# DLRM tower: main loop software-pipelined across tile pairs, PSUM ring bookkeeping rebuilt with one semaphore per kind of copy, group transposes done on 16-bit halves

A Trainium2 kernel in raw Bass, reviewed for correctness before it was run.

## The reference

~~~python
import numpy as np
import jax
import jax.numpy as jnp
def _softmax(x, axis=-1):
    return jax.nn.softmax(x, axis=axis)
def _gelu(x):
    return jax.nn.gelu(x, approximate=True)
def _silu(x):
    return jax.nn.silu(x)
def _sigmoid(x):
    return jax.nn.sigmoid(x)
def _layernorm(x, axis=-1, eps=1e-05):
    m = jnp.mean(x, axis=axis, keepdims=True)
    v = jnp.var(x, axis=axis, keepdims=True)
    return (x - m) / jnp.sqrt(v + eps)
def _scatter_add(tgt, idx, src, axis=0):
    return tgt.at[idx].add(src)
def _segment_sum(src, seg, n):
    return jax.ops.segment_sum(src, seg, n)
kernel_name = 'mk_dlrm_tower_d1_rec_r8_5e6451'
def setup_inputs(seed: int=0):
    np.random.seed(seed)
    _w = jnp.asarray
    def _rec_inputs():
        import jax
        import jax.numpy as jnp
        _tk = jax.random.key(seed)
        ids = jnp.stack([jax.random.randint(jax.random.fold_in(_tk, 200 + f), (2048,), 0, v, jnp.int32) for f, v in enumerate([1000, 12500, 12500, 125000, 1000, 12500, 1250, 1000, 12500, 1000, 1250, 1250, 12500, 12500, 1250, 12500, 1000, 1000, 12500, 1250, 1000, 1000, 1250, 1250, 1250, 1000])], axis=1)
        tbl_0 = 0.05 * jax.random.normal(jax.random.fold_in(_tk, 500 + 0), (1000, 128), jnp.float32)
        tbl_1 = 0.05 * jax.random.normal(jax.random.fold_in(_tk, 500 + 1), (12500, 128), jnp.float32)
        tbl_2 = 0.05 * jax.random.normal(jax.random.fold_in(_tk, 500 + 2), (12500, 128), jnp.float32)
        tbl_3 = 0.05 * jax.random.normal(jax.random.fold_in(_tk, 500 + 3), (125000, 128), jnp.float32)
        tbl_4 = 0.05 * jax.random.normal(jax.random.fold_in(_tk, 500 + 4), (1000, 128), jnp.float32)
        tbl_5 = 0.05 * jax.random.normal(jax.random.fold_in(_tk, 500 + 5), (12500, 128), jnp.float32)
        tbl_6 = 0.05 * jax.random.normal(jax.random.fold_in(_tk, 500 + 6), (1250, 128), jnp.float32)
        tbl_7 = 0.05 * jax.random.normal(jax.random.fold_in(_tk, 500 + 7), (1000, 128), jnp.float32)
        tbl_8 = 0.05 * jax.random.normal(jax.random.fold_in(_tk, 500 + 8), (12500, 128), jnp.float32)
        tbl_9 = 0.05 * jax.random.normal(jax.random.fold_in(_tk, 500 + 9), (1000, 128), jnp.float32)
        tbl_10 = 0.05 * jax.random.normal(jax.random.fold_in(_tk, 500 + 10), (1250, 128), jnp.float32)
        tbl_11 = 0.05 * jax.random.normal(jax.random.fold_in(_tk, 500 + 11), (1250, 128), jnp.float32)
        tbl_12 = 0.05 * jax.random.normal(jax.random.fold_in(_tk, 500 + 12), (12500, 128), jnp.float32)
        tbl_13 = 0.05 * jax.random.normal(jax.random.fold_in(_tk, 500 + 13), (12500, 128), jnp.float32)
        tbl_14 = 0.05 * jax.random.normal(jax.random.fold_in(_tk, 500 + 14), (1250, 128), jnp.float32)
        tbl_15 = 0.05 * jax.random.normal(jax.random.fold_in(_tk, 500 + 15), (12500, 128), jnp.float32)
        tbl_16 = 0.05 * jax.random.normal(jax.random.fold_in(_tk, 500 + 16), (1000, 128), jnp.float32)
        tbl_17 = 0.05 * jax.random.normal(jax.random.fold_in(_tk, 500 + 17), (1000, 128), jnp.float32)
        tbl_18 = 0.05 * jax.random.normal(jax.random.fold_in(_tk, 500 + 18), (12500, 128), jnp.float32)
        tbl_19 = 0.05 * jax.random.normal(jax.random.fold_in(_tk, 500 + 19), (1250, 128), jnp.float32)
        tbl_20 = 0.05 * jax.random.normal(jax.random.fold_in(_tk, 500 + 20), (1000, 128), jnp.float32)
        tbl_21 = 0.05 * jax.random.normal(jax.random.fold_in(_tk, 500 + 21), (1000, 128), jnp.float32)
        tbl_22 = 0.05 * jax.random.normal(jax.random.fold_in(_tk, 500 + 22), (1250, 128), jnp.float32)
        tbl_23 = 0.05 * jax.random.normal(jax.random.fold_in(_tk, 500 + 23), (1250, 128), jnp.float32)
        tbl_24 = 0.05 * jax.random.normal(jax.random.fold_in(_tk, 500 + 24), (1250, 128), jnp.float32)
        tbl_25 = 0.05 * jax.random.normal(jax.random.fold_in(_tk, 500 + 25), (1000, 128), jnp.float32)
        _rk = jax.random.fold_in(_tk, 7)
        r_bottom_output = -0.000520686 + 1.00062 * jax.random.normal(jax.random.fold_in(_rk, 101), (2048, 128), jnp.float32)
        W_top1 = 0.0456912 * jax.random.normal(jax.random.fold_in(_tk, 801), (479, 512), jnp.float32)
        W_top2 = 0.0441942 * jax.random.normal(jax.random.fold_in(_tk, 802), (512, 256), jnp.float32)
        W_top3 = 0.0625 * jax.random.normal(jax.random.fold_in(_tk, 803), (256, 1), jnp.float32)
        b_top1 = jnp.zeros((512,), jnp.float32)
        b_top2 = jnp.zeros((256,), jnp.float32)
        return (r_bottom_output, ids, tbl_0, tbl_1, tbl_2, tbl_3, tbl_4, tbl_5, tbl_6, tbl_7, tbl_8, tbl_9, tbl_10, tbl_11, tbl_12, tbl_13, tbl_14, tbl_15, tbl_16, tbl_17, tbl_18, tbl_19, tbl_20, tbl_21, tbl_22, tbl_23, tbl_24, tbl_25, W_top1, b_top1, W_top2, b_top2, W_top3)
    r_bottom_output, ids, tbl_0, tbl_1, tbl_2, tbl_3, tbl_4, tbl_5, tbl_6, tbl_7, tbl_8, tbl_9, tbl_10, tbl_11, tbl_12, tbl_13, tbl_14, tbl_15, tbl_16, tbl_17, tbl_18, tbl_19, tbl_20, tbl_21, tbl_22, tbl_23, tbl_24, tbl_25, W_top1, b_top1, W_top2, b_top2, W_top3 = _rec_inputs()
    def _L0_rec_setup():
        import jax, jax.numpy as jnp
        import numpy as np
        NUM_FEATURES = 27
        _TRIU_I, _TRIU_J = np.triu_indices(NUM_FEATURES, k=1)
        key = jax.random.key(seed)
        k1, k2 = jax.random.split(key)
        bottom_output = jax.random.normal(k1, (2048, 128), dtype=jnp.float32)
        embeddings = jax.random.normal(k2, (2048, 26, 128), dtype=jnp.float32)
        return {'bottom_output': bottom_output, 'embeddings': embeddings}
    _L0_rec_all = _L0_rec_setup()
    _L0_rec_in = {k: v for k, v in _L0_rec_all.items() if k in ()}
    del _L0_rec_all
    return {'r_bottom_output': r_bottom_output, 'ids': ids, 'tbl_0': tbl_0, 'tbl_1': tbl_1, 'tbl_2': tbl_2, 'tbl_3': tbl_3, 'tbl_4': tbl_4, 'tbl_5': tbl_5, 'tbl_6': tbl_6, 'tbl_7': tbl_7, 'tbl_8': tbl_8, 'tbl_9': tbl_9, 'tbl_10': tbl_10, 'tbl_11': tbl_11, 'tbl_12': tbl_12, 'tbl_13': tbl_13, 'tbl_14': tbl_14, 'tbl_15': tbl_15, 'tbl_16': tbl_16, 'tbl_17': tbl_17, 'tbl_18': tbl_18, 'tbl_19': tbl_19, 'tbl_20': tbl_20, 'tbl_21': tbl_21, 'tbl_22': tbl_22, 'tbl_23': tbl_23, 'tbl_24': tbl_24, 'tbl_25': tbl_25, 'W_top1': W_top1, 'b_top1': b_top1, 'W_top2': W_top2, 'b_top2': b_top2, 'W_top3': W_top3}
def reference(r_bottom_output, ids, tbl_0, tbl_1, tbl_2, tbl_3, tbl_4, tbl_5, tbl_6, tbl_7, tbl_8, tbl_9, tbl_10, tbl_11, tbl_12, tbl_13, tbl_14, tbl_15, tbl_16, tbl_17, tbl_18, tbl_19, tbl_20, tbl_21, tbl_22, tbl_23, tbl_24, tbl_25, W_top1, b_top1, W_top2, b_top2, W_top3):
    import jax
    import jax.numpy as jnp
    def _L0_rec_ref(bottom_output, embeddings):
        import jax, jax.numpy as jnp
        import numpy as np
        NUM_FEATURES = 27
        _TRIU_I, _TRIU_J = np.triu_indices(NUM_FEATURES, k=1)
        all_emb = jnp.concatenate([bottom_output[:, None, :], embeddings], axis=1)
        gram = jnp.einsum('bfd,bgd->bfg', all_emb, all_emb)
        return gram[:, _TRIU_I, _TRIU_J]
    e = jnp.stack([tbl_0[ids[:, 0]], tbl_1[ids[:, 1]], tbl_2[ids[:, 2]], tbl_3[ids[:, 3]], tbl_4[ids[:, 4]], tbl_5[ids[:, 5]], tbl_6[ids[:, 6]], tbl_7[ids[:, 7]], tbl_8[ids[:, 8]], tbl_9[ids[:, 9]], tbl_10[ids[:, 10]], tbl_11[ids[:, 11]], tbl_12[ids[:, 12]], tbl_13[ids[:, 13]], tbl_14[ids[:, 14]], tbl_15[ids[:, 15]], tbl_16[ids[:, 16]], tbl_17[ids[:, 17]], tbl_18[ids[:, 18]], tbl_19[ids[:, 19]], tbl_20[ids[:, 20]], tbl_21[ids[:, 21]], tbl_22[ids[:, 22]], tbl_23[ids[:, 23]], tbl_24[ids[:, 24]], tbl_25[ids[:, 25]]], axis=1)
    z = _L0_rec_ref(r_bottom_output, e)
    z = z.reshape(z.shape[0], -1)
    h = jnp.concatenate([z, r_bottom_output], axis=1)
    h = jnp.maximum(h @ W_top1 + b_top1, 0.0)
    h = jnp.maximum(h @ W_top2 + b_top2, 0.0)
    y = h @ W_top3
    return y
_drawn_inputs = setup_inputs
def setup_inputs(seed=0):
    import zlib
    import numpy as np
    out = dict(_drawn_inputs(seed))
    spreads = {'b_top1': (0.0, 0.1), 'b_top2': (0.0, 0.1)}
    factors = {}
    for name, (base, spread) in spreads.items():
        noise = np.random.default_rng([zlib.crc32(name.encode()), seed]).standard_normal(out[name].shape)
        drawn = base * np.exp(spread * noise) if base else spread * noise
        out[name] = jnp.asarray(drawn.astype(out[name].dtype))
    for name, factor in factors.items():
        out[name] = (out[name] * factor).astype(out[name].dtype)
    return out
~~~

## The kernel before

This version passed the check below.

~~~python
import concourse.bass as bass
from concourse import mybir
from contextlib import ExitStack
def dlrm_tower(nc, bottom, ids, ids_small, tables, small, w1, b1, w2, b2, w3, out):
    fp32 = mybir.dt.float32
    i32 = mybir.dt.int32
    i16 = mybir.dt.int16
    bf16 = mybir.dt.bfloat16
    ALU = mybir.AluOpType
    ACT = mybir.ActivationFunctionType
    B, D = bottom.shape
    NT = len(tables)
    NS = len(small)
    F = 1 + NT + NS
    P = 128
    TILES = B // P
    PAIRS = TILES // 2
    GF = 4
    GROUPS = (1 + NT + GF - 1) // GF
    FP = 32
    H = F // 2
    W = F + H
    Q = 32
    KT = 3
    KP = F * H // KT
    N1, N2 = w1.shape[1], w2.shape[1]
    C1, C2 = N1 // P, N2 // P
    NP = 2 * P
    PARTS = 3
    SC = 8
    SP = small[0].shape[0] // SC
    SU = (NS + 1) // 2
    SG = P // FP
    UG = 8
    UNITS = Q // UG
    RB = 4
    A, V = "scalar", "vector"
    GROUP_BY = [A, V, A, A, V, A, A][:GROUPS]
    SMALL_BY = [A, V, A, V][:SU]
    UNIT_BY = [A, V] * (UNITS // 2)
    USES = [(("small", u), SMALL_BY[u]) for u in range(SU)]
    USES += [(("group", 0, g), GROUP_BY[g]) for g in range(GROUPS)]
    USES += [(("group", 1, g), GROUP_BY[g]) for g in range(GROUPS)]
    USES += [(("z", 0), V), (("z", 1), V), (("h1", 0), A), (("h1", 1), A), (("h2",), A), (("y",), V)]
    NAMES = [name for name, _ in USES]
    BY = [by for _, by in USES]
    PER = {by: BY.count(by) for by in (A, V)}
    BANK = [n % RB for n in range(len(USES))]
    assert len(GROUP_BY) == GROUPS and F <= FP and C1 == 4 and C2 * NP == 512
    ctx = ExitStack()
    with ctx:
        def sb(name, shape, dt):
            return ctx.enter_context(nc.sbuf_tensor(name, shape, dt))
        def sem(name):
            return ctx.enter_context(nc.semaphore(name))
        ident = sb("ident", [P, P], fp32)
        idx = sb("idx", [P, 2, NT], i32)
        e = sb("e", [P, 2, 1 + NT, D], fp32)
        eT = sb("eT", [P, 2, P, FP], fp32)
        rT = sb("rT", [P, NP], fp32)
        parts = sb("parts", [SP, NS, PARTS, SC, D], bf16)
        row_of = sb("row_of", [SP, SC], fp32)
        row_of_i = sb("row_of_i", [SP, SC], i32)
        ids_b = sb("ids_b", [P, NS, NP], i32)
        ids_h = sb("ids_h", [P, NS, NP], i16)
        onehot = sb("onehot", [SP, SC, NS, NP], bf16)
        gr = sb("gr", [P, 2, Q, F], fp32)
        z = sb("z", [P, 2, Q, W], fp32)
        zc = sb("zc", [P, 2, F * H], fp32)
        zT = sb("zT", [KP, KT, NP], fp32)
        w1z = sb("w1z", [KP, KT, N1], fp32)
        w1r = sb("w1r", [D, N1], fp32)
        w2s = sb("w2s", [P, C1, N2], fp32)
        w3s = sb("w3s", [P, C2], fp32)
        b1s = sb("b1s", [P, C1], fp32)
        b2s = sb("b2s", [P, C2], fp32)
        h1 = sb("h1", [P, C1, NP], fp32)
        h2 = sb("h2", [P, C2, NP], fp32)
        y = sb("y", [1, B], fp32)
        ring = [ctx.enter_context(nc.psum_tensor(f"ring{i}", [P, 512], fp32)) for i in range(RB)]
        gram = [ctx.enter_context(nc.psum_tensor(f"gram{i}", [P, 2, 512], fp32)) for i in range(2)]
        s_ident0 = sem("ident_cleared")
        s_ident = sem("ident_ready")
        s_w = sem("weights_loaded")
        s_idx = [sem(f"idx_loaded{k}") for k in range(2)]
        s_r = [sem(f"bottom_loaded{k}") for k in range(2)]
        s_g = [[sem(f"gathered{k}_{g}") for g in range(GROUPS)] for k in range(2)]
        s_tr = sem("group_transposed")
        s_emptied = {A: sem("emptied_by_scalar"), V: sem("emptied_by_vector")}
        s_gram = sem("gram_done")
        s_z = sem("z_ready")
        s_iota = sem("rows_numbered")
        s_row_of = sem("row_of_ready")
        s_ids_b = sem("small_ids_loaded")
        s_ids_h = sem("small_ids_narrowed")
        s_onehot = sem("onehot_ready")
        s_tab = [sem(f"small_table_loaded{j}") for j in range(NS)]
        s_split = {A: sem("split_by_scalar"), V: sem("split_by_vector")}
        s_pad = sem("eT_padding_cleared")
        s_small = sem("small_summed")
        s_unit = {A: sem("unit_copied_by_scalar"), V: sem("unit_copied_by_vector")}
        s_zc = sem("pairs_packed")
        s_zp = sem("z_transposed")
        s_h1p = sem("h1_summed")
        s_h2p = sem("h2_summed")
        s_yp = sem("y_summed")
        s_out = sem("out_stored")
        s_tile_turn = sem("tile_turn")
        s_group_turn = sem("group_turn")
        def slots(g):
            return range(GF * g, min(GF * (g + 1), 1 + NT))
        def bank(name):
            return ring[BANK[NAMES.index(name)]]
        def emptied(i, use):
            by = BY[use]
            return i * PER[by] + (PER[by] + BY[:use + 1].count(by))
        def wait_copied(engine, i, *names):
            for by in (A, V):
                last = max((n for n in map(NAMES.index, names) if BY[n] == by), default=None)
                if last is not None:
                    engine.wait_ge(s_emptied[by], emptied(i, last))
        def z_pairs(k):
            flat = z[:, k, :, :].rearrange("p f w -> p (f w)")
            skew = flat[:, 0:(Q * W) // (W + 1) * (W + 1)].rearrange("p (f w) -> p f w", w=W + 1)
            return skew[:, 0:F, 1:H + 1]
        def group_copy(copy, k, g):
            n = len(slots(g))
            src = bank(("group", k, g))[:, 0:n * P].rearrange("p (f b) -> p b f", f=n)
            return copy(eT[:, k, :, GF * g:GF * g + n], src)
        def small_copy(copy, u):
            n = min(2, NS - 2 * u)
            f = 1 + NT + 2 * u
            src = bank(("small", u))[:, 0:n * NP].rearrange("p (f b) -> p b f", f=n)
            return copy(eT[:].rearrange("p k b f -> p (k b) f")[:, :, f:f + n], src)
        ids_t = ids.rearrange("(t p) f -> t p f", p=P)
        bottom_t = bottom.rearrange("(t p) d -> t p d", p=P)
        whole = eT[:].rearrange("p k b f -> p (k b f)")[0:SP, :].rearrange("p (j c d) -> p j c d", c=SC, d=D)
        block = ctx.enter_context(nc.Block())
        @block.sync
        def _(sp):
            def load_tile(t, k):
                sp.dma_start(idx[:, k, :], ids_t[t]).then_inc(s_idx[k], 16)
                sp.dma_start(e[:, k, 0, :], bottom_t[t]).then_inc(s_r[k], 16)
            def load_small_ids(i):
                src = ids_small[:, bass.ds(i * NP, NP)].rearrange("(o j) b -> o j b", o=1)
                sp.dma_start(ids_b[:], src.to_broadcast([P, NS, NP])).then_inc(s_ids_b, 16)
            load_tile(0, 0)
            load_tile(1, 1)
            load_small_ids(0)
            for j in range(NS):
                sp.dma_start(whole[:, j], small[j].rearrange("(p c) d -> p c d", c=SC)).then_inc(s_tab[j], 16)
            sp.dma_start(w1z[:], w1[0:KT * KP, :].rearrange("(m p) n -> p m n", p=KP)).then_inc(s_w, 16)
            sp.dma_start(w1r[:], w1[KT * KP:KT * KP + D, :]).then_inc(s_w, 16)
            sp.dma_start(w2s[:], w2.rearrange("(c p) n -> p c n", p=P)).then_inc(s_w, 16)
            with nc.allow_non_contiguous_dma(reason="small vectors"):
                sp.dma_start(w3s[:], w3.rearrange("(c p) o -> p (c o)", p=P)).then_inc(s_w, 16)
                sp.dma_start(b1s[:], b1.rearrange("(c p) -> p c", p=P)).then_inc(s_w, 16)
                sp.dma_start(b2s[:], b2.rearrange("(c p) -> p c", p=P)).then_inc(s_w, 16)
            sp.wait_ge(s_ids_h, 1)
            load_small_ids(1)
            with sp.Fori(1, PAIRS) as i:
                sp.wait_ge(s_ids_h, i + 1)
                sp.sem_inc(s_tile_turn, 1)
                load_small_ids(i + 1)
                for k in range(2):
                    sp.wait_ge(s_tr, (i - 1) * (2 * GROUPS) + (k + 1) * GROUPS)
                    sp.sem_inc(s_tile_turn, 1)
                    load_tile(i * 2 + k, k)
            wait_copied(sp, PAIRS - 1, ("y",))
            sp.dma_start(out.rearrange("b o -> o b"), y[:]).then_inc(s_out, 16)
            sp.wait_ge(s_out, 16)
        @block.gpsimd
        def _(pool):
            nc.gpsimd.memset(ident[:], 0.0).then_inc(s_ident0, 1)
            pool.wait_ge(s_ident0, 1)
            nc.gpsimd.affine_select(out=ident[:], in_=ident[:], compare_op=ALU.not_equal, fill=1.0,
                                    base=0, pattern=[[-1, P]], channel_multiplier=1).then_inc(s_ident, 1)
            nc.gpsimd.iota(row_of_i[:], pattern=[[1, SC]], base=0, channel_multiplier=SC).then_inc(s_iota, 1)
            def gathers(i, k, first):
                pool.wait_ge(s_idx[k], i * 16 + 16)
                pool.sem_inc(s_group_turn, 1)
                for g in range(GROUPS):
                    if not first:
                        pool.wait_ge(s_tr, (i - 1) * (2 * GROUPS) + (k * GROUPS + g + 1))
                        pool.sem_inc(s_group_turn, 1)
                    for s in slots(g):
                        if s:
                            nc.gpsimd.indirect_dma_start(
                                out=e[:, k, s, :], out_offset=None, in_=tables[s - 1],
                                in_offset=bass.IndirectOffsetOnAxis(ap=idx[:, k, s - 1:s], axis=0),
                            ).then_inc(s_g[k][g], 16)
            for k in range(2):
                gathers(0, k, True)
            with pool.Fori(1, PAIRS) as i:
                for k in range(2):
                    gathers(i, k, False)
        @block.tensor
        def _(pe):
            def take(i, name):
                n = NAMES.index(name)
                same = [m for m in range(len(USES)) if BANK[m] == BANK[n]]
                before = [m for m in same if m < n]
                if before:
                    pe.wait_ge(s_emptied[BY[before[-1]]], emptied(i, before[-1]))
                else:
                    pe.wait_ge(s_emptied[BY[same[-1]]], emptied(i, same[-1]) - PER[BY[same[-1]]])
                return bank(name)
            def small_tables(i):
                pe.wait_ge(s_onehot, i + 1)
                for u in range(SU):
                    dst = take(i, ("small", u))
                    for n in range(min(2, NS - 2 * u)):
                        j = 2 * u + n
                        for part in range(PARTS):
                            for c in range(SC):
                                last = nc.tensor.matmul(dst[:, n * NP:(n + 1) * NP], parts[:, j, part, c, :],
                                                        onehot[:, c, j, :], start=part == 0 and c == 0,
                                                        stop=part == PARTS - 1 and c == SC - 1)
                    last.then_inc(s_small, 1)
            def transposes(i, k):
                pe.wait_ge(s_r[k], i * 16 + 16)
                for g in range(GROUPS):
                    pe.wait_ge(s_g[k][g], (i + 1) * (16 * len([s for s in slots(g) if s])))
                    dst = take(i, ("group", k, g))
                    for n, s in enumerate(slots(g)):
                        last = nc.tensor.transpose(dst[:, n * P:(n + 1) * P], e[:, k, s, :], ident[:])
                    last.then_inc(s_tr, 1)
            def grams(i, k):
                wait_copied(pe, i, *[("small", u) for u in range(SU)], *[("group", k, g) for g in range(GROUPS)])
                for u in range(UNITS):
                    pe.wait_ge(s_unit[UNIT_BY[u]], i * UNITS + (k * UNITS // 2 + u // 2 + 1))
                    for n in range(UG):
                        v = eT[:, k, SG * (UG * u + n):SG * (UG * u + n + 1), :]
                        per = UG // 2
                        col = n % per * SG * F
                        last = nc.tensor.matmul(gram[u % 2][:, n // per, col:col + SG * F],
                                                v.rearrange("p s f -> p (s f)"), v[:, :, 0:F],
                                                start=True, stop=True, skip_group_check=True)
                    last.then_inc(s_gram, 1)
            def z_transposes(i, k):
                pe.wait_ge(s_zc, i * 2 + (k + 1))
                dst = take(i, ("z", k))
                for m in range(KT):
                    last = nc.tensor.transpose(dst[0:KP, m * P:(m + 1) * P], zc[:, k, m * KP:(m + 1) * KP], ident[:])
                last.then_inc(s_zp, 1)
            def mlp(i):
                wait_copied(pe, i, ("z", 0), ("z", 1))
                for u in range(2):
                    dst = take(i, ("h1", u))
                    for v in range(2):
                        c = 2 * u + v
                        o = dst[:, v * NP:(v + 1) * NP]
                        for m in range(KT):
                            nc.tensor.matmul(o, w1z[:, m, c * P:(c + 1) * P], zT[:, m, :],
                                             start=m == 0, stop=False)
                        last = nc.tensor.matmul(o, w1r[:, c * P:(c + 1) * P], rT[:], start=False, stop=True)
                    last.then_inc(s_h1p, 1)
                dst = take(i, ("h2",))
                wait_copied(pe, i, ("h1", 0), ("h1", 1))
                for v in range(C2):
                    for c in range(C1):
                        last = nc.tensor.matmul(dst[:, v * NP:(v + 1) * NP], w2s[:, c, v * P:(v + 1) * P],
                                                h1[:, c, :], start=c == 0, stop=c == C1 - 1)
                last.then_inc(s_h2p, 1)
                dst = take(i, ("y",))
                wait_copied(pe, i, ("h2",))
                for c in range(C2):
                    last = nc.tensor.matmul(dst[0:1, 0:NP], w3s[:, c:c + 1], h2[:, c, :],
                                            start=c == 0, stop=c == C2 - 1)
                last.then_inc(s_yp, 1)
            pe.wait_ge(s_ident, 1)
            pe.wait_ge(s_w, 16 * 6)
            pe.wait_ge(s_split[A], 2 * NS)
            pe.wait_ge(s_split[V], 2 * NS)
            pe.wait_ge(s_pad, 1)
            with pe.Fori(0, PAIRS) as i:
                small_tables(i)
                transposes(i, 0)
                grams(i, 0)
                transposes(i, 1)
                z_transposes(i, 0)
                grams(i, 1)
                z_transposes(i, 1)
                mlp(i)
        def copy_small(engine, copy, by, i):
            for u in range(SU):
                if SMALL_BY[u] == by:
                    engine.wait_ge(s_small, i * SU + (u + 1))
                    small_copy(copy, u).then_inc(s_emptied[by], 1)
        def copy_groups(engine, copy, by, i, k):
            for g in range(GROUPS):
                if GROUP_BY[g] == by:
                    engine.wait_ge(s_tr, i * (2 * GROUPS) + (k * GROUPS + g + 1))
                    if g == 0:
                        copy(rT[:, k * P:(k + 1) * P], bank(("group", k, g))[:, 0:P])
                    group_copy(copy, k, g).then_inc(s_emptied[by], 1)
        def copy_units(engine, copy, by, i, k):
            engine.wait_ge(s_z, i * 2 + (k + 1))
            for u in range(UNITS):
                if UNIT_BY[u] == by:
                    engine.wait_ge(s_gram, i * (2 * UNITS) + (k * UNITS + u + 1))
                    for s in range(SG):
                        rows = slice(FP * s, FP * (s + 1))
                        src = gram[u % 2][rows, :, 0:UG // 2 * SG * F].rearrange("p h (g w) -> p h g w", w=SG * F)
                        dst = gr[rows, k, UG * u:UG * (u + 1), :].rearrange("p (h g) f -> p h g f", h=2)
                        last = copy(dst, src[:, :, :, s * F:(s + 1) * F])
                    last.then_inc(s_unit[by], 1)
        @block.scalar
        def _(act):
            for j in range(NS):
                act.wait_ge(s_tab[j], 16)
                nc.scalar.copy(parts[:, j, 0], whole[:, j]).then_inc(s_split[A], 1)
            for j in range(NS):
                act.wait_ge(s_split[V], j + 1)
                nc.scalar.copy(parts[:, j, 1], whole[:, j]).then_inc(s_split[A], 1)
            act.wait_ge(s_w, 16 * 6)
            act.sem_inc(s_emptied[A], PER[A])
            act.sem_inc(s_unit[A], 1)
            def pack(i, k):
                act.wait_ge(s_z, i * 2 + (k + 3))
                nc.scalar.copy(zc[:, k, :].rearrange("p (f o) -> p f o", f=F), z_pairs(k)).then_inc(s_zc, 1)
            with act.Fori(0, PAIRS) as i:
                copy_small(act, nc.scalar.copy, A, i)
                copy_groups(act, nc.scalar.copy, A, i, 0)
                copy_units(act, nc.scalar.copy, A, i, 0)
                copy_groups(act, nc.scalar.copy, A, i, 1)
                pack(i, 0)
                copy_units(act, nc.scalar.copy, A, i, 1)
                pack(i, 1)
                for u in range(2):
                    act.wait_ge(s_h1p, i * 2 + (u + 1))
                    for v in range(2):
                        c = 2 * u + v
                        last = nc.scalar.activation(h1[:, c, :], bank(("h1", u))[:, v * NP:(v + 1) * NP], ACT.Relu,
                                                    bias=b1s[:, c:c + 1])
                    last.then_inc(s_emptied[A], 1)
                act.wait_ge(s_h2p, i + 1)
                for v in range(C2):
                    last = nc.scalar.activation(h2[:, v, :], bank(("h2",))[:, v * NP:(v + 1) * NP], ACT.Relu,
                                                bias=b2s[:, v:v + 1])
                last.then_inc(s_emptied[A], 1)
        @block.vector
        def _(dve):
            copy = nc.vector.tensor_copy
            dve.sem_inc(s_z, 2)
            dve.sem_inc(s_emptied[V], PER[V])
            dve.sem_inc(s_unit[V], 1)
            def one_hot(i):
                dve.wait_ge(s_ids_b, i * 16 + 16)
                copy(ids_h[:], ids_b[:]).then_inc(s_ids_h, 1)
                dve.wait_ge(s_ids_h, i + 1)
                for c in range(SC):
                    last = nc.vector.tensor_scalar(onehot[:, c], ids_h[0:SP], row_of[:, c:c + 1], None, ALU.is_equal)
                last.then_inc(s_onehot, 1)
            dve.wait_ge(s_iota, 1)
            copy(row_of[:], row_of_i[:]).then_inc(s_row_of, 1)
            dve.wait_ge(s_row_of, 1)
            one_hot(0)
            for part in range(2):
                for j in range(NS):
                    dve.wait_ge(s_split[A], part * NS + j + 1)
                    dst = parts[:, j, 2] if part else whole[:, j]
                    nc.vector.tensor_tensor(dst, whole[:, j], parts[:, j, part], ALU.subtract).then_inc(s_split[V], 1)
            dve.wait_ge(s_split[V], 2 * NS)
            nc.vector.memset(eT[:, :, :, F:FP], 0.0).then_inc(s_pad, 1)
            def gram_rows(i, k):
                for by in (A, V):
                    dve.wait_ge(s_unit[by], i * UNITS + ((k + 1) * UNITS // 2 + 1))
                nc.vector.transpose(z[:, k, :, 0:F].rearrange("p f g -> p g f"),
                                    gr[:, k].rearrange("p q g -> p g q"))
                nc.vector.transpose(z[:, k, :, F:W].rearrange("p f g -> p g f"),
                                    gr[:, k, :, 0:H].rearrange("p q g -> p g q")).then_inc(s_z, 1)
            def copy_pairs(i, k):
                dve.wait_ge(s_zp, i * 2 + (k + 1))
                src = bank(("z", k))[0:KP, 0:KT * P].rearrange("p (m s q) -> p m q s", m=KT, s=SG)
                dst = zT[:, :, k * P:(k + 1) * P].rearrange("p m (q s) -> p m q s", s=SG)
                copy(dst, src).then_inc(s_emptied[V], 1)
            with dve.Fori(0, PAIRS) as i:
                copy_small(dve, copy, V, i)
                dve.wait_ge(s_small, i * SU + SU)
                one_hot(i + 1)
                copy_groups(dve, copy, V, i, 0)
                copy_units(dve, copy, V, i, 0)
                gram_rows(i, 0)
                copy_groups(dve, copy, V, i, 1)
                copy_pairs(i, 0)
                copy_units(dve, copy, V, i, 1)
                gram_rows(i, 1)
                copy_pairs(i, 1)
                dve.wait_ge(s_yp, i + 1)
                copy(y[:, bass.ds(i * NP, NP)], bank(("y",))[0:1, 0:NP]).then_inc(s_emptied[V], 1)
SMALL = [0, 4, 7, 9, 16]
def kernel(**inputs):
    import numpy as np
    import concourse.bacc as bacc
    from concourse.bass_utils import run_bass_kernel_spmd
    F, H, PAIR = 27, 13, 256
    gathered = [t for t in range(F - 1) if t not in SMALL]
    feature = [0] + [1 + t for t in gathered] + [1 + t for t in SMALL]
    place = {pair: n for n, pair in enumerate(zip(*np.triu_indices(F, k=1)))}
    order = [place[tuple(sorted((feature[f], feature[(f + o) % F])))] for f in range(F) for o in range(1, H + 1)]
    w1 = np.asarray(inputs["W_top1"])
    ids = np.asarray(inputs["ids"])
    ids_small = np.pad(ids[:, SMALL].T, ((0, 0), (0, PAIR)))
    arrays = {"bottom": inputs["r_bottom_output"], "ids": ids[:, gathered], "ids_small": ids_small}
    for t in range(F - 1):
        arrays[f"table{t}"] = inputs[f"tbl_{t}"]
    arrays |= {"w1": np.concatenate([w1[order], w1[len(order):]]), "b1": inputs["b_top1"],
               "w2": inputs["W_top2"], "b2": inputs["b_top2"], "w3": inputs["W_top3"]}
    arrays = {name: np.ascontiguousarray(a) for name, a in arrays.items()}
    nc = bacc.Bacc("TRN2", target_bir_lowering=False, num_devices=1)
    ap = {name: nc.dram_tensor(name, a.shape, mybir.dt.from_np(a.dtype), kind="ExternalInput").ap()
          for name, a in arrays.items()}
    out = nc.dram_tensor("out", (arrays["bottom"].shape[0], 1), mybir.dt.float32, kind="ExternalOutput").ap()
    dlrm_tower(nc, ap["bottom"], ap["ids"], ap["ids_small"], [ap[f"table{t}"] for t in gathered],
               [ap[f"table{t}"] for t in SMALL], ap["w1"], ap["b1"], ap["w2"], ap["b2"], ap["w3"], out)
    r = run_bass_kernel_spmd(nc, [arrays], core_ids=[0])
    return r.results[0]["out"]
~~~

## The change

The change overlaps the interaction and MLP work of one tile pair with the table sums, transposes and Gram products of the next. It peels a prologue and an epilogue off an eight-trip loop. A `STEP` list gives each PSUM ring use its order and pair offset, so `take` can derive which copy must finish before a bank is reused. The group transposes now move fp32 data as two interleaved bf16 halves against a bf16 identity, and the halves are reassembled by uint16 copies. The transposed bottom row is taken from `eT` instead of PSUM.

~~~diff
--- before.py
+++ after.py
@@ -4,8 +4,9 @@
 def dlrm_tower(nc, bottom, ids, ids_small, tables, small, w1, b1, w2, b2, w3, out):
     fp32 = mybir.dt.float32
     i32 = mybir.dt.int32
     i16 = mybir.dt.int16
+    u16 = mybir.dt.uint16
     bf16 = mybir.dt.bfloat16
     ALU = mybir.AluOpType
     ACT = mybir.ActivationFunctionType
     B, D = bottom.shape
@@ -34,27 +35,31 @@
     UG = 8
     UNITS = Q // UG
     RB = 4
     A, V = "scalar", "vector"
-    GROUP_BY = [A, V, A, A, V, A, A][:GROUPS]
+    GROUP_BY = [V, A, A, V, A, A, V][:GROUPS]
     SMALL_BY = [A, V, A, V][:SU]
     UNIT_BY = [A, V] * (UNITS // 2)
-    USES = [(("small", u), SMALL_BY[u]) for u in range(SU)]
-    USES += [(("group", 0, g), GROUP_BY[g]) for g in range(GROUPS)]
-    USES += [(("group", 1, g), GROUP_BY[g]) for g in range(GROUPS)]
-    USES += [(("z", 0), V), (("z", 1), V), (("h1", 0), A), (("h1", 1), A), (("h2",), A), (("y",), V)]
-    NAMES = [name for name, _ in USES]
-    BY = [by for _, by in USES]
-    PER = {by: BY.count(by) for by in (A, V)}
-    BANK = [n % RB for n in range(len(USES))]
+    STEP = [(("group", 1, g), 0) for g in range(GROUPS)]
+    STEP += [(("z", 0), 0)]
+    STEP += [(("small", u), 1) for u in range(SU)]
+    STEP += [(("group", 0, g), 1) for g in range(GROUPS)]
+    STEP += [(("z", 1), 0), (("h1", 0), 0), (("h1", 1), 0), (("h2", 0), 0), (("y", 0), 0)]
+    NAMES = [name for name, _ in STEP]
+    BANK = {name: n % RB for n, name in enumerate(NAMES)}
+    BY = {("z", 0): V, ("z", 1): V, ("h1", 0): A, ("h1", 1): A, ("h2", 0): A, ("y", 0): V}
+    BY |= {("small", u): SMALL_BY[u] for u in range(SU)}
+    BY |= {("group", k, g): GROUP_BY[g] for k in range(2) for g in range(GROUPS)}
+    AHEAD = ("z", "h1", "h2", "y")
     assert len(GROUP_BY) == GROUPS and F <= FP and C1 == 4 and C2 * NP == 512
     ctx = ExitStack()
     with ctx:
         def sb(name, shape, dt):
             return ctx.enter_context(nc.sbuf_tensor(name, shape, dt))
         def sem(name):
             return ctx.enter_context(nc.semaphore(name))
         ident = sb("ident", [P, P], fp32)
+        ident_b = sb("ident_b", [P, P], bf16)
         idx = sb("idx", [P, 2, NT], i32)
         e = sb("e", [P, 2, 1 + NT, D], fp32)
         eT = sb("eT", [P, 2, P, FP], fp32)
         rT = sb("rT", [P, NP], fp32)
@@ -80,14 +85,15 @@
         ring = [ctx.enter_context(nc.psum_tensor(f"ring{i}", [P, 512], fp32)) for i in range(RB)]
         gram = [ctx.enter_context(nc.psum_tensor(f"gram{i}", [P, 2, 512], fp32)) for i in range(2)]
         s_ident0 = sem("ident_cleared")
         s_ident = sem("ident_ready")
+        s_ident_b = sem("ident_b_ready")
         s_w = sem("weights_loaded")
         s_idx = [sem(f"idx_loaded{k}") for k in range(2)]
         s_r = [sem(f"bottom_loaded{k}") for k in range(2)]
         s_g = [[sem(f"gathered{k}_{g}") for g in range(GROUPS)] for k in range(2)]
         s_tr = sem("group_transposed")
-        s_emptied = {A: sem("emptied_by_scalar"), V: sem("emptied_by_vector")}
+        s_copied = {key: sem(f"{key[0]}_copied_by_{key[1]}") for key in sorted({(n[0], BY[n]) for n in NAMES})}
         s_gram = sem("gram_done")
         s_z = sem("z_ready")
         s_iota = sem("rows_numbered")
         s_row_of = sem("row_of_ready")
@@ -109,30 +115,32 @@
         s_group_turn = sem("group_turn")
         def slots(g):
             return range(GF * g, min(GF * (g + 1), 1 + NT))
         def bank(name):
-            return ring[BANK[NAMES.index(name)]]
-        def emptied(i, use):
-            by = BY[use]
-            return i * PER[by] + (PER[by] + BY[:use + 1].count(by))
+            return ring[BANK[name]]
+        def key(name):
+            return name[0], BY[name]
+        def copied(i, name):
+            same = sorted(n for n in NAMES if key(n) == key(name))
+            return i * len(same) + (same.index(name) + 1 + len(same) * (name[0] in AHEAD))
         def wait_copied(engine, i, *names):
-            for by in (A, V):
-                last = max((n for n in map(NAMES.index, names) if BY[n] == by), default=None)
-                if last is not None:
-                    engine.wait_ge(s_emptied[by], emptied(i, last))
+            for k in sorted({key(n) for n in names}):
+                engine.wait_ge(s_copied[k], copied(i, max(n for n in names if key(n) == k)))
         def z_pairs(k):
             flat = z[:, k, :, :].rearrange("p f w -> p (f w)")
             skew = flat[:, 0:(Q * W) // (W + 1) * (W + 1)].rearrange("p (f w) -> p f w", w=W + 1)
             return skew[:, 0:F, 1:H + 1]
         def group_copy(copy, k, g):
-            n = len(slots(g))
-            src = bank(("group", k, g))[:, 0:n * P].rearrange("p (f b) -> p b f", f=n)
-            return copy(eT[:, k, :, GF * g:GF * g + n], src)
+            n = 2 * len(slots(g))
+            src = bank(("group", k, g))[:, :].bitcast(u16)[:, 0:n * P].rearrange("p (f b) -> p b f", f=n)
+            return copy(eT16[:, k, :, 2 * GF * g:2 * GF * g + n], src)
         def small_copy(copy, u):
             n = min(2, NS - 2 * u)
             f = 1 + NT + 2 * u
             src = bank(("small", u))[:, 0:n * NP].rearrange("p (f b) -> p b f", f=n)
             return copy(eT[:].rearrange("p k b f -> p (k b) f")[:, :, f:f + n], src)
+        eT16 = eT[:].rearrange("p k b f -> p (k b f)").bitcast(u16).rearrange("p (k b f) -> p k b f", k=2, b=P)
+        e16 = e[:].rearrange("p k s d -> p (k s d)").bitcast(bf16).rearrange("p (k s d h) -> p k s h d", k=2, d=D, h=2)
         ids_t = ids.rearrange("(t p) f -> t p f", p=P)
         bottom_t = bottom.rearrange("(t p) d -> t p d", p=P)
         whole = eT[:].rearrange("p k b f -> p (k b f)")[0:SP, :].rearrange("p (j c d) -> p j c d", c=SC, d=D)
         block = ctx.enter_context(nc.Block())
@@ -165,9 +173,9 @@
                 for k in range(2):
                     sp.wait_ge(s_tr, (i - 1) * (2 * GROUPS) + (k + 1) * GROUPS)
                     sp.sem_inc(s_tile_turn, 1)
                     load_tile(i * 2 + k, k)
-            wait_copied(sp, PAIRS - 1, ("y",))
+            wait_copied(sp, PAIRS - 1, ("y", 0))
             sp.dma_start(out.rearrange("b o -> o b"), y[:]).then_inc(s_out, 16)
             sp.wait_ge(s_out, 16)
         @block.gpsimd
         def _(pool):
@@ -197,14 +205,15 @@
         @block.tensor
         def _(pe):
             def take(i, name):
                 n = NAMES.index(name)
-                same = [m for m in range(len(USES)) if BANK[m] == BANK[n]]
+                same = [m for m in range(len(STEP)) if BANK[NAMES[m]] == BANK[name]]
                 before = [m for m in same if m < n]
-                if before:
-                    pe.wait_ge(s_emptied[BY[before[-1]]], emptied(i, before[-1]))
-                else:
-                    pe.wait_ge(s_emptied[BY[same[-1]]], emptied(i, same[-1]) - PER[BY[same[-1]]])
+                m = (before or same)[-1]
+                step = i - STEP[n][1] if before else i - STEP[n][1] - 1
+                value = copied(step + STEP[m][1], NAMES[m])
+                if not isinstance(value, int) or value > 0:
+                    pe.wait_ge(s_copied[key(NAMES[m])], value)
                 return bank(name)
             def small_tables(i):
                 pe.wait_ge(s_onehot, i + 1)
                 for u in range(SU):
@@ -222,9 +231,12 @@
                 for g in range(GROUPS):
                     pe.wait_ge(s_g[k][g], (i + 1) * (16 * len([s for s in slots(g) if s])))
                     dst = take(i, ("group", k, g))
                     for n, s in enumerate(slots(g)):
-                        last = nc.tensor.transpose(dst[:, n * P:(n + 1) * P], e[:, k, s, :], ident[:])
+                        for h in range(2):
+                            at = (2 * n + h) * P
+                            last = nc.tensor.transpose(dst[:, :].bitcast(bf16)[:, at:at + P], e16[:, k, s, h, :],
+                                                       ident_b[:])
                     last.then_inc(s_tr, 1)
             def grams(i, k):
                 wait_copied(pe, i, *[("small", u) for u in range(SU)], *[("group", k, g) for g in range(GROUPS)])
                 for u in range(UNITS):
@@ -254,47 +266,54 @@
                             nc.tensor.matmul(o, w1z[:, m, c * P:(c + 1) * P], zT[:, m, :],
                                              start=m == 0, stop=False)
                         last = nc.tensor.matmul(o, w1r[:, c * P:(c + 1) * P], rT[:], start=False, stop=True)
                     last.then_inc(s_h1p, 1)
-                dst = take(i, ("h2",))
+                dst = take(i, ("h2", 0))
                 wait_copied(pe, i, ("h1", 0), ("h1", 1))
                 for v in range(C2):
                     for c in range(C1):
                         last = nc.tensor.matmul(dst[:, v * NP:(v + 1) * NP], w2s[:, c, v * P:(v + 1) * P],
                                                 h1[:, c, :], start=c == 0, stop=c == C1 - 1)
                 last.then_inc(s_h2p, 1)
-                dst = take(i, ("y",))
-                wait_copied(pe, i, ("h2",))
+                dst = take(i, ("y", 0))
+                wait_copied(pe, i, ("h2", 0))
                 for c in range(C2):
                     last = nc.tensor.matmul(dst[0:1, 0:NP], w3s[:, c:c + 1], h2[:, c, :],
                                             start=c == 0, stop=c == C2 - 1)
                 last.then_inc(s_yp, 1)
             pe.wait_ge(s_ident, 1)
+            pe.wait_ge(s_ident_b, 1)
             pe.wait_ge(s_w, 16 * 6)
             pe.wait_ge(s_split[A], 2 * NS)
             pe.wait_ge(s_split[V], 2 * NS)
             pe.wait_ge(s_pad, 1)
-            with pe.Fori(0, PAIRS) as i:
-                small_tables(i)
-                transposes(i, 0)
-                grams(i, 0)
+            small_tables(0)
+            transposes(0, 0)
+            grams(0, 0)
+            with pe.Fori(0, PAIRS - 1) as i:
                 transposes(i, 1)
+                grams(i, 1)
                 z_transposes(i, 0)
-                grams(i, 1)
+                small_tables(i + 1)
+                transposes(i + 1, 0)
+                grams(i + 1, 0)
                 z_transposes(i, 1)
                 mlp(i)
+            transposes(PAIRS - 1, 1)
+            grams(PAIRS - 1, 1)
+            z_transposes(PAIRS - 1, 0)
+            z_transposes(PAIRS - 1, 1)
+            mlp(PAIRS - 1)
         def copy_small(engine, copy, by, i):
             for u in range(SU):
                 if SMALL_BY[u] == by:
                     engine.wait_ge(s_small, i * SU + (u + 1))
-                    small_copy(copy, u).then_inc(s_emptied[by], 1)
+                    small_copy(copy, u).then_inc(s_copied["small", by], 1)
         def copy_groups(engine, copy, by, i, k):
             for g in range(GROUPS):
                 if GROUP_BY[g] == by:
                     engine.wait_ge(s_tr, i * (2 * GROUPS) + (k * GROUPS + g + 1))
-                    if g == 0:
-                        copy(rT[:, k * P:(k + 1) * P], bank(("group", k, g))[:, 0:P])
-                    group_copy(copy, k, g).then_inc(s_emptied[by], 1)
+                    group_copy(copy, k, g).then_inc(s_copied["group", by], 1)
         def copy_units(engine, copy, by, i, k):
             engine.wait_ge(s_z, i * 2 + (k + 1))
             for u in range(UNITS):
                 if UNIT_BY[u] == by:
@@ -313,46 +332,61 @@
             for j in range(NS):
                 act.wait_ge(s_split[V], j + 1)
                 nc.scalar.copy(parts[:, j, 1], whole[:, j]).then_inc(s_split[A], 1)
             act.wait_ge(s_w, 16 * 6)
-            act.sem_inc(s_emptied[A], PER[A])
+            act.sem_inc(s_copied["h1", A], 2)
+            act.sem_inc(s_copied["h2", A], 1)
             act.sem_inc(s_unit[A], 1)
             def pack(i, k):
                 act.wait_ge(s_z, i * 2 + (k + 3))
                 nc.scalar.copy(zc[:, k, :].rearrange("p (f o) -> p f o", f=F), z_pairs(k)).then_inc(s_zc, 1)
-            with act.Fori(0, PAIRS) as i:
-                copy_small(act, nc.scalar.copy, A, i)
-                copy_groups(act, nc.scalar.copy, A, i, 0)
-                copy_units(act, nc.scalar.copy, A, i, 0)
-                copy_groups(act, nc.scalar.copy, A, i, 1)
-                pack(i, 0)
-                copy_units(act, nc.scalar.copy, A, i, 1)
-                pack(i, 1)
+            def hidden(i):
                 for u in range(2):
                     act.wait_ge(s_h1p, i * 2 + (u + 1))
                     for v in range(2):
                         c = 2 * u + v
                         last = nc.scalar.activation(h1[:, c, :], bank(("h1", u))[:, v * NP:(v + 1) * NP], ACT.Relu,
                                                     bias=b1s[:, c:c + 1])
-                    last.then_inc(s_emptied[A], 1)
+                    last.then_inc(s_copied["h1", A], 1)
                 act.wait_ge(s_h2p, i + 1)
                 for v in range(C2):
-                    last = nc.scalar.activation(h2[:, v, :], bank(("h2",))[:, v * NP:(v + 1) * NP], ACT.Relu,
+                    last = nc.scalar.activation(h2[:, v, :], bank(("h2", 0))[:, v * NP:(v + 1) * NP], ACT.Relu,
                                                 bias=b2s[:, v:v + 1])
-                last.then_inc(s_emptied[A], 1)
+                last.then_inc(s_copied["h2", A], 1)
+            copy = nc.scalar.copy
+            copy_small(act, copy, A, 0)
+            copy_groups(act, copy, A, 0, 0)
+            copy_units(act, copy, A, 0, 0)
+            with act.Fori(0, PAIRS - 1) as i:
+                copy_groups(act, copy, A, i, 1)
+                pack(i, 0)
+                copy_units(act, copy, A, i, 1)
+                copy_small(act, copy, A, i + 1)
+                copy_groups(act, copy, A, i + 1, 0)
+                pack(i, 1)
+                copy_units(act, copy, A, i + 1, 0)
+                hidden(i)
+            copy_groups(act, copy, A, PAIRS - 1, 1)
+            pack(PAIRS - 1, 0)
+            copy_units(act, copy, A, PAIRS - 1, 1)
+            pack(PAIRS - 1, 1)
+            hidden(PAIRS - 1)
         @block.vector
         def _(dve):
             copy = nc.vector.tensor_copy
             dve.sem_inc(s_z, 2)
-            dve.sem_inc(s_emptied[V], PER[V])
+            dve.sem_inc(s_copied["z", V], 2)
+            dve.sem_inc(s_copied["y", V], 1)
             dve.sem_inc(s_unit[V], 1)
             def one_hot(i):
                 dve.wait_ge(s_ids_b, i * 16 + 16)
                 copy(ids_h[:], ids_b[:]).then_inc(s_ids_h, 1)
                 dve.wait_ge(s_ids_h, i + 1)
                 for c in range(SC):
                     last = nc.vector.tensor_scalar(onehot[:, c], ids_h[0:SP], row_of[:, c:c + 1], None, ALU.is_equal)
                 last.then_inc(s_onehot, 1)
+            dve.wait_ge(s_ident, 1)
+            copy(ident_b[:], ident[:]).then_inc(s_ident_b, 1)
             dve.wait_ge(s_iota, 1)
             copy(row_of[:], row_of_i[:]).then_inc(s_row_of, 1)
             dve.wait_ge(s_row_of, 1)
             one_hot(0)
@@ -373,23 +407,38 @@
             def copy_pairs(i, k):
                 dve.wait_ge(s_zp, i * 2 + (k + 1))
                 src = bank(("z", k))[0:KP, 0:KT * P].rearrange("p (m s q) -> p m q s", m=KT, s=SG)
                 dst = zT[:, :, k * P:(k + 1) * P].rearrange("p m (q s) -> p m q s", s=SG)
-                copy(dst, src).then_inc(s_emptied[V], 1)
-            with dve.Fori(0, PAIRS) as i:
+                copy(rT[:, k * P:(k + 1) * P], eT[:, k, :, 0])
+                copy(dst, src).then_inc(s_copied["z", V], 1)
+            def copy_y(i):
+                dve.wait_ge(s_yp, i + 1)
+                copy(y[:, bass.ds(i * NP, NP)], bank(("y", 0))[0:1, 0:NP]).then_inc(s_copied["y", V], 1)
+            def small_step(i):
                 copy_small(dve, copy, V, i)
                 dve.wait_ge(s_small, i * SU + SU)
                 one_hot(i + 1)
-                copy_groups(dve, copy, V, i, 0)
-                copy_units(dve, copy, V, i, 0)
-                gram_rows(i, 0)
+            small_step(0)
+            copy_groups(dve, copy, V, 0, 0)
+            copy_units(dve, copy, V, 0, 0)
+            gram_rows(0, 0)
+            with dve.Fori(0, PAIRS - 1) as i:
                 copy_groups(dve, copy, V, i, 1)
+                copy_units(dve, copy, V, i, 1)
                 copy_pairs(i, 0)
-                copy_units(dve, copy, V, i, 1)
                 gram_rows(i, 1)
+                small_step(i + 1)
+                copy_groups(dve, copy, V, i + 1, 0)
+                copy_units(dve, copy, V, i + 1, 0)
                 copy_pairs(i, 1)
-                dve.wait_ge(s_yp, i + 1)
-                copy(y[:, bass.ds(i * NP, NP)], bank(("y",))[0:1, 0:NP]).then_inc(s_emptied[V], 1)
+                gram_rows(i + 1, 0)
+                copy_y(i)
+            copy_groups(dve, copy, V, PAIRS - 1, 1)
+            copy_units(dve, copy, V, PAIRS - 1, 1)
+            copy_pairs(PAIRS - 1, 0)
+            gram_rows(PAIRS - 1, 1)
+            copy_pairs(PAIRS - 1, 1)
+            copy_y(PAIRS - 1)
 SMALL = [0, 4, 7, 9, 16]
 def kernel(**inputs):
     import numpy as np
     import concourse.bacc as bacc
~~~

## The check

The check is the build for the chip, then a run in the instruction-level simulator with its race detector on. The run must end, and the outputs must be finite and agree with the reference within bounds. The ways it can end:

A. it passes
B. a data race: two accesses to the same memory (SBUF, PSUM or DRAM) that nothing orders, a PSUM bank conflict among them
C. a semaphore race: a wait that different increments can meet, or an increment or clear that is not ordered with a wait and can change what the wait sees
D. deadlock or hang: instructions wait on each other for ever, whether the build finds the cycle, the simulator stops, or the run times out
E. NaN or inf turns up in an output or on the way
F. wrong values: finite, but they differ from the reference by more than the check allows
G. a read of memory that was never written or still holds another tile's data, or an access out of bounds
H. the build refuses the kernel: no space, an operand or instruction that the hardware rules do not allow, or a check of the builder such as low-precision accumulation
I. the chip stops the program with an error

## The review, before the run

Sizes: NT=21, NS=5, GROUPS=6, SU=3, PAIRS=8, UNITS=4, RB=4. `GROUP_BY` is [V,A,A,V,A,A], so each pair adds 8 to `s_copied["group",A]` and 4 to `s_copied["group",V]`.

**Ring order.** `STEP` has 21 entries, and bank is index mod 4.
- Bank 0: group(1,0), group(1,4), small1, group(0,2), z1, y.
- Bank 1: group(1,1), group(1,5), small2, group(0,3), h1_0.
- Bank 2: group(1,2), z0, group(0,0), group(0,4), h1_1.
- Bank 3: group(1,3), small0, group(0,1), group(0,5), h2.

**Prologue.** `take(0, ("small", u))` yields zero or negative integers and is skipped. group(0,0) waits for z ≥ 1, which the initial increment of 2 meets. The first group(1,*) waits fall on the pre-credited y, h1 and h2. The real previous users were drained by `wait_copied` in `grams(0, 0)`. Safe.

**Loop, trips 0 to 6.** `take(i, ("z", 1))` follows group(0,2) of pair i+1 and waits for 8(i+1)+2. `transposes(i + 1, 0)` in the same trip feeds that copy. h1_0 waits for 4(i+1)+2 on V; h1_1 and h2 wait for 8(i+1)+3 and 8(i+1)+4 on A. All are reachable. The engine orders agree, and no cycle appears inside a trip.

**Epilogue, the place that deserves least trust.** `z_transposes(PAIRS - 1, 1)` calls `take(7, ("z", 1))`.
- `before[-1]` is index 12, which is ("group",0,2) with offset 1.
- `step` is 7, and `value = copied(step + STEP[m][1], NAMES[m])` is `copied(8, ("group",0,2))` = 8·8+2 = 66.
- The scalar engine increments that semaphore 4 times in the prologue, 8 in each of 7 trips and 4 in the epilogue: 64 in all, with no initial credit.

Pair 8 does not exist, and `take` has no upper bound to match its `value > 0` guard. PE therefore waits for ever. `mlp(PAIRS - 1)` would ask for the same missing pair: h1_0 wants 34 of 32 on V, h1_1 wants 67 of 64, and h2 wants 68 of 64. DVE then stalls in `copy_pairs(PAIRS - 1, 1)`, ACT in `hidden`, and SP on y.

**Checked and found safe:**
- eT: small copies for i+1 write both halves, but `s_small` rises only after `grams(i, 1)` on PE.
- rT: written after `s_zp`, which follows the previous `mlp` on PE. Its source `eT[:, k, :, 0]` is ordered through `grams` and `s_zp`.
- z, zc, zT: `gram_rows(i+1, k)` follows `copy_pairs(i, k)`, which proves the pack and the z transpose are done.
- gr and gram: `s_z` and `s_unit` keep their (i,k) order, and the initial credits of 2 and 1 still fit.
- onehot and ids: nine id loads give 144, which `one_hot(8)` needs. The padding covers its columns.
- e, idx and gathers: `s_tr` still rises in order (0,0), (0,1), (1,0), and so on.
- ident_b: PE waits on `s_ident_b`.

**Halves and dtypes.** e16 splits each fp32 into h=0 and h=1. Column block 2n+h lands in uint16 slot 2·slot+h of eT16, so the bits rejoin correctly. Eight blocks of 128 bf16 fill exactly 2 KiB. Per the Trainium skill, "PSUM — Partial Sum Buffer", a 2-byte transpose writes pairs as 4-byte words. Unit step and even aligned runs make that harmless here. uint16 values pass exactly through fp32 copies.

The remaining doubt is that low halves read as bf16 contain NaN and inf patterns. A transpose modelled as arithmetic, or a finiteness check on the way, would object before the epilogue. The skill's page says transposes write the input dtype uncast, so a bit move is likelier.

**Build.** SBUF use is about 165 KiB per partition, and all eight PSUM banks are used as before. `bitcast` across element sizes and `(i - 1)` evaluated at i=0 are small risks.

Chances: A 2%, B 4%, C 3%, D 77%, E 6%, F 2%, G 1%, H 4%, I 1%.

Forecast: D.

## The result

The version deadlocked.

~~~text
DeadlockException: Deadlock detected!
simulate(): machine quiescent with 20 timeline(s) still parked — deadlock:
  core 0 I-1234: parked on DeviceAcquire { device: Engine { engine: PE, component: WAIT_STAGE }, role: OTHER, parts: DeviceParts { mask: 65535, mode: 0 } }
  core 0 I-1234: parked on SemWait { wait: SyncWait { sync_type: semaphore, id: 121, ant_name: Some("group_copied_by_scalar"), wait_mode: sem_ge_imm, wait_value: Some(66), wait_reg: None }, receive_overhead_ns: 29 }
  core 0 I-1235: parked on DeviceAcquire { device: Engine { engine: PE, component: WAIT_STAGE }, role: OTHER, parts: DeviceParts { mask: 65535, mode: 0 } }
  core 0 I-1236: parked on DeviceAcquire { device: Engine { engine: PE, component: WAIT_STAGE }, role: OTHER, parts: DeviceParts { mask: 65535, mode: 0 } }
  core 0 I-1238: parked on DeviceAcquire { device: Engine { engine: PE, component: WAIT_STAGE }, role: OTHER, parts: DeviceParts { mask: 65535, mode: 0 } }
  core 0 I-123: parked on SemWait { wait: SyncWait { sync_type: semaphore, id: 127, ant_name: Some("y_copied_by_vector"), wait_mode: sem_ge_imm, wait_value: Some(9), wait_reg: None }, receive_overhead_ns: 0 }
  core 0 I-1459: parked on SemWait { wait: SyncWait { sync_type: semaphore, id: 149, ant_name: Some("h1_summed"), wait_mode: sem_ge_imm, wait_value: Some(15), wait_reg: None }, receive_overhead_ns: 8 }
  core 0 I-1460: parked on DeviceAcquire { device: Engine { engine: Activation, component: WAIT_STAGE }, role: OTHER, parts: DeviceParts { mask: 65535, mode: 0 } }
  core 0 I-1462: parked on DeviceAcquire { device: Engine { engine: Activation, component: WAIT_STAGE }, role: OTHER, parts: DeviceParts { mask: 65535, mode: 0 } }
  core 0 I-1463: parked on DeviceAcquire { device: Engine { engine: Activation, component: WAIT_STAGE }, role: OTHER, parts: DeviceParts { mask: 65535, mode: 0 } }
  core 0 I-1465: parked on DeviceAcquire { device: Engine { engine: Activation, component: WAIT_STAGE }, role: OTHER, parts: DeviceParts { mask: 65535, mode: 0 } }
  core 0 I-1466: parked on DeviceAcquire { device: Engine { engine: Activation, component: WAIT_STAGE }, role: OTHER, parts: DeviceParts { mask: 65535, mode: 0 } }
  core 0 I-1698: parked on SemWait { wait: SyncWait { sync_type: semaphore, id: 148, ant_name: Some("z_transposed"), wait_mode: sem_ge_imm, wait_value: Some(16), wait_reg: None }, receive_overhead_ns: 7 }
  core 0 I-1699: parked on DeviceAcquire { device: Engine { engine: DVE, component: WAIT_STAGE }, role: OTHER, parts: DeviceParts { mask: 65535, mode: 0 } }
[cut]
~~~

## The repair

A later version passed the same check. Against the failing version:

~~~diff
--- before.py
+++ after.py
@@ -206,7 +206,8 @@
         def _(pe):
             def take(i, name):
                 n = NAMES.index(name)
-                same = [m for m in range(len(STEP)) if BANK[NAMES[m]] == BANK[name]]
+                last = isinstance(i, int) and i == PAIRS - 1 and not STEP[n][1]
+                same = [m for m in range(len(STEP)) if BANK[NAMES[m]] == BANK[name] and not (last and STEP[m][1])]
                 before = [m for m in same if m < n]
                 m = (before or same)[-1]
                 step = i - STEP[n][1] if before else i - STEP[n][1] - 1
~~~

## Why

The fault lies in `take`, which works out the ring wait, together with the peeled epilogue that calls it for the last pair.

`STEP` describes one steady trip. There the small-table sums and the `("group", 0, g)` transposes carry offset 1, because trip i runs them for pair i+1. For any later use in the same bank, `before[-1]` may be such an entry. `take` then asks for the copy of pair `step + STEP[m][1]`. That is right in trips 0 to 6, where `transposes(i + 1, 0)` precedes `z_transposes(i, 1)`. The epilogue leaves out those pair-ahead uses, but `take` still counts them.

**The arithmetic**
- `z_transposes(PAIRS - 1, 1)` calls `take(7, ("z", 1))`. That use has index 16, so it sits in bank 0, and the last earlier entry there is index 12, `("group", 0, 2)`, with offset 1.
- `copied(8, ("group", 0, 2))` has eight names under its key, and this one sorts at position 1. The value is 8·8+2 = 66.
- ACT raises that semaphore 4 times in the prologue, 8 times in each of seven trips and 4 times in the epilogue. The total is 64, and there is no initial credit.

The parked PE instruction I-1234 shows `group_copied_by_scalar` with `wait_value: Some(66)`. Inside the loop the same call asks for 8(i+1)+2, at most 58 at i = 6, so 66 belongs to the epilogue call.

**Code order.** On PE the waiter stands after `transposes(PAIRS - 1, 1)`, `grams(PAIRS - 1, 1)` and `z_transposes(PAIRS - 1, 0)`, and before `mlp(PAIRS - 1)`. On ACT the last `copy_groups` comes before `hidden(PAIRS - 1)`. ACT is parked on `h1_summed` at 15 = 7·2+1, which is the first wait of `hidden`, so it has already passed every group copy. No instruction on any engine is left to supply 65 or 66.

This is not a cycle in which each side holds something. PE waits for increments that do not exist, and the others wait for PE, directly or through DVE. DVE waits for `z_transposed` at 16 in `copy_pairs(PAIRS - 1, 1)`, ACT for h1, and the sync engine for `y_copied_by_vector` at 9.

**The repair.** `last` is true only for a literal i equal to `PAIRS - 1` and a use whose own offset is 0. The new clause in `same` then drops every offset-1 entry. Four waits change:

| Use | Failing version waits for | Repaired version waits for |
|---|---|---|
| z1 | group(0,2), A, 66 of 64 | group(1,4), A, 63 |
| h1_0 | group(0,3), V, 34 of 32 | group(1,5), A, 64 |
| h1_1 | group(0,4), A, 67 of 64 | z0, V, 17 |
| h2 | group(0,5), A, 68 of 64 | group(1,3), V, 32 |

Each new target is the use that really held the bank last in the epilogue, and each value is reached (z ends at 18). So the repair cures the fault and keeps the bank protection; it does not merely drop a wait. The waits of group(1,*), z0 and y at i = 7 come out as before, because their predecessors have offset 0. The loop is untouched, since `isinstance(i, int)` is meant to be false for the loop variable. Both lines of the repair are needed, and neither concerns anything else.

The bf16 halves, the uint16 copies and the new `rT` source are the same in the version that passed, so they had no part in the stop.

**Not settled.** The message does not print semaphore values, so 64 is a count from the code. The three excess waits in `mlp` were never reached, and the tail of the message is cut.

## On a chip

The wait would hang a chip too, because by the code's own counts no instruction ever raises the semaphore past 64. The Trainium skill, "Debugging Trainium Hangs", names an unsatisfiable semaphore wait as a cause of kernel hangs, which end in an execution timeout; no chip run is shown.

## The review in hindsight

The review was right in letter and in cause. The deciding step was to evaluate `take` for the epilogue on its own, not to extend the result for trips 0 to 6: "`value = copied(step + STEP[m][1], NAMES[m])` is `copied(8, ("group",0,2))` = 8·8+2 = 66", set against a total of 64 increments. The tool printed the same semaphore and the same 66.

Its other stalls also match: DVE in `copy_pairs(PAIRS - 1, 1)`, ACT in `hidden`, and the sync engine on y. The three further excess waits it listed in `mlp` are, with the one at 66, the four waits that the repair changes.

Its remaining doubt, that low halves read as bf16 would raise NaN on the way, is closed for this check by the later version, which kept the half transposes and passed.

## What to carry to other kernels

When a loop is software-pipelined, evaluate every computed wait again for the peeled prologue and epilogue, with the literal index put in. A table that describes one steady trip can name predecessors that the peeled parts do not run: here a guard and the initial credits covered the missing pair before the first, and nothing covered the missing pair after the last. For each semaphore, compare the largest value waited for with the total of increments over prologue, all trips and epilogue. A repair should point the wait at the use that really held the bank last, so that reuse stays protected.
